# A change to a kernel

A Trainium2 kernel in raw Bass. Each change is traced through the code before it is run; then its result is given, and at the end why.

## The inputs

From the reference program:

~~~python
kernel_name = 'mk_macaron_d1_jaxref_r8_86c20f'
_drawn_inputs = setup_inputs
def setup_inputs(seed: int=0):
    np.random.seed(seed)
    _w = jnp.asarray
    def _L0_attn_setup():
        import jax, jax.numpy as jnp
        import numpy as np
        H = 512
        D = H // 4
        key = jax.random.key(seed)
        k1, k2, k3, k4, k5 = jax.random.split(key, 5)
        x = jax.random.normal(k1, (4, 512, H), dtype=jnp.float32)
        s_in = 1.0 / np.sqrt(H)
        Wqkv = jax.random.normal(k2, (H, 3 * D), dtype=jnp.float32) * s_in
        bqkv = jax.random.normal(k3, (3 * D,), dtype=jnp.float32) * 0.01
        Wo = jax.random.normal(k4, (D, H), dtype=jnp.float32) * (1.0 / np.sqrt(D))
        bo = jax.random.normal(k5, (H,), dtype=jnp.float32) * 0.01
        return {'x': x, 'Wqkv': Wqkv, 'bqkv': bqkv, 'Wo': Wo, 'bo': bo}
    _L0_attn_in = _L0_attn_setup()
    def _L0_ffn_setup():
        import jax, jax.numpy as jnp
        import numpy as np
        DIM = 512
        INTER = 128
        E = 16
        GROUPS = 4
        LIM = 2
        K = 2
        SHARED_INTER = 2 * INTER
        SCALE = 1.0
        key = jax.random.key(seed)
        ks = jax.random.split(key, 16)
        def n(k, shape, s=0.02):
            return jax.random.normal(k, shape, jnp.float32) * s
        return {'x': jax.random.normal(ks[0], (1, 256, DIM), jnp.float32), 'router_w': n(ks[1], (DIM, E)), 'router_b': n(ks[2], (E,)), 'router_bias': n(ks[3], (E,), 1.0), 'ew1': n(ks[4], (E, DIM, INTER)), 'eb1': n(ks[5], (E, INTER)), 'ew2': n(ks[6], (E, DIM, INTER)), 'eb2': n(ks[7], (E, INTER)), 'ew3': n(ks[8], (E, INTER, DIM)), 'eb3': n(ks[9], (E, DIM)), 'sw1': n(ks[10], (DIM, SHARED_INTER)), 'sb1': n(ks[11], (SHARED_INTER,)), 'sw2': n(ks[12], (DIM, SHARED_INTER)), 'sb2': n(ks[13], (SHARED_INTER,)), 'sw3': n(ks[14], (SHARED_INTER, DIM)), 'sb3': n(ks[15], (DIM,))}
    _L0_ffn_in = _L0_ffn_setup()
    _d = {'L0_attn_x': _L0_attn_in['x'], 'L0_attn_Wqkv': _L0_attn_in['Wqkv'], 'L0_attn_bqkv': _L0_attn_in['bqkv'], 'L0_attn_Wo': _L0_attn_in['Wo'], 'L0_attn_bo': _L0_attn_in['bo'], 'L0_ffn_router_w': _L0_ffn_in['router_w'], 'L0_ffn_router_b': _L0_ffn_in['router_b'], 'L0_ffn_router_bias': _L0_ffn_in['router_bias'], 'L0_ffn_ew1': _L0_ffn_in['ew1'], 'L0_ffn_eb1': _L0_ffn_in['eb1'], 'L0_ffn_ew2': _L0_ffn_in['ew2'], 'L0_ffn_eb2': _L0_ffn_in['eb2'], 'L0_ffn_ew3': _L0_ffn_in['ew3'], 'L0_ffn_eb3': _L0_ffn_in['eb3'], 'L0_ffn_sw1': _L0_ffn_in['sw1'], 'L0_ffn_sb1': _L0_ffn_in['sb1'], 'L0_ffn_sw2': _L0_ffn_in['sw2'], 'L0_ffn_sb2': _L0_ffn_in['sb2'], 'L0_ffn_sw3': _L0_ffn_in['sw3'], 'L0_ffn_sb3': _L0_ffn_in['sb3']}
    _x0 = _d['L0_attn_x']
    _d['L0_attn_x'] = jax.random.normal(jax.random.fold_in(jax.random.key(seed), 1), (4, 512, 512), dtype=_x0.dtype)
    del _x0
    return _d
def setup_inputs(seed=0):
    import zlib
    import numpy as np
    out = dict(_drawn_inputs(seed))
    spreads = {}
    factors = {'L0_attn_bqkv': 5.206,
     'L0_attn_bo': 5.815,
     'L0_ffn_router_w': 8.0,
     'L0_ffn_router_b': 198.504,
     'L0_ffn_eb1': 8.0,
     'L0_ffn_eb2': 8.0,
     'L0_ffn_sb1': 33.4,
     'L0_ffn_sb2': 32.104}
    for name, (base, spread) in spreads.items():
        noise = np.random.default_rng([zlib.crc32(name.encode()), seed]).standard_normal(out[name].shape)
        drawn = base * np.exp(spread * noise) if base else spread * noise
        out[name] = jnp.asarray(drawn.astype(out[name].dtype))
    for name, factor in factors.items():
        out[name] = (out[name] * factor).astype(out[name].dtype)
    return out
~~~

## The kernel

This version passes the check below. Parts that the changes do not touch are left out, as marked.

~~~python
import concourse.bass as bass
from concourse import mybir
from contextlib import ExitStack
P = 128
D = 512
KC = D // P
T = 2048
NT = T // P
G = 4
GT = NT // G
GW = GT * P
E = 16
EG = 4
TOPK = 2
FI = 128
SI = 256
SF = SI // P
HD = 128
EPS = 1e-5
SCALE = float(HD) ** -0.5
# ... lines 21 to 26 stand in the diff
C_REV16 = C_B + NBP
C_REV4 = C_REV16 + 16
C_THR = C_REV4 + 4
C_TK = C_THR + 16
# ... lines 31 to 37 stand in the diff
C_RBIAS = C_RB + 16
NKEEP = C_RBIAS + 16
# ... lines 40 to 46 stand in the diff
            return ctx.enter_context(nc.sbuf_tensor(name, shape, dt))
# ... lines 48 to 58 stand in the diff
        b12 = sb("b12", [P, 2 * FI], BF16)
        b3 = sb("b3", [P, D], BF16)
# ... lines 61 to 65 left out
        gates = sb("gates", [P, TOPK, NT])
# ... lines 67 to 81 left out
        xn = sb("xn", [P, 2, D])
        xT = sb("xT", [P, 3, KC, GW])
# ... lines 84 to 89 stand in the diff
        qT, kT = work[:, 2048:2560], work[:, 2560:3072]
# ... lines 91 to 96 left out
        slot_i, r_i, b_i = (a.bitcast(I32) for a in r32[3:6])
        sh_z = work[:, 4608:5632].rearrange("p (s n) -> p s n", s=2)
# ... lines 99 to 115 stand in the diff
        bn_s = sem("tile_stats_ready")
# ... lines 117 to 121 left out
        xn_out = [sem(f"xn_stored{n}") for n in range(7)]
        tr_s = sem("transposed")
        trc_s = sem("transposed_copied")
        logit_s = sem("logits_done")
# ... lines 126 to 131 stand in the diff
        lb_s = sem("router_exp_in")
# ... lines 133 to 142 left out
        gT_s, gTc_s = sem("block_transposed"), sem("block_transposed_copied")
        egu_s, esilu_s, eh_s = sem("block_gate_up"), sem("block_silu"), sem("block_h")
        ehT_s, ehTc_s = sem("block_h_transposed"), sem("block_h_transposed_copied")
        ed_s, yo_s = sem("block_down"), sem("block_out_ready")
# ... lines 147 to 154 left out
        def before_scores(g):
            return ("f1", g - 1) if 1 <= g < G - 1 else None
        def beside_softmax(g):
            return ("a", g + 1) if g < G - 1 else ("f1", G - 2)
        fills = [("f0", g, i) for g in range(G) for i in range(GT)] + [("a", 0, i) for i in range(GT)]
        for g in range(G):
            if before_scores(g):
                fills += [(*before_scores(g), i) for i in range(GT)]
            for i in range(GT):
# ... lines 164 to 169 stand in the diff
            return [n for n in range(j) if XN_AT[n] == XN_AT[j]]
        def stores_from(slot, tiles):
            return sum(XN_AT[n] == slot and LN_TILE[n][0] != "a" for n in tiles)
        BN_AT = {("f0", g): (g + 1) * GT for g in range(G)} | {("a", g): NT + (g + 1) * GT for g in range(2)}
# ... lines 174 to 179 stand in the diff
        ring_count = lambda l, b, s: b * (16 // RING) + (ring_base(l, s) - s * (16 // RING))
        places = [shared[:, n * 1024:(n + 1) * 1024] for n in range(2)] + [work[:, 3584 + n * 1024:4608 + n * 1024] for n in range(2)]
# ... lines 182 to 189 left out
        def _(sp):
            def load_results(l, t):
                n = l * NT + t
                if t == 0:
                    for s in range(RING):
                        sp.wait_ge(put_s[s], ring_base(l + 1, s))
                    sp.wait_ge(zadd_s, NT * (l + 1))
                before = [m for m in range(n) if YIN_AT[m] == YIN_AT[n]]
                if before:
                    sp.wait_ge(comb_s, before[-1] + 1)
                yv = y_d[l].rearrange("(k t p) n -> t p k n", k=TOPK, p=P)
# ... lines 201 to 217 stand in the diff
            for l in range(2):
                for t in range(NT):
                    load_results(l, t)
        @block.gpsimd
        def _(pool):
# ... lines 223 to 225 left out
            def shared_part(l, g):
                u = SH(l, g)
# ... lines 228 to 233 stand in the diff
                    t = g * GT + i
                    pool.wait_ge(zc_s, u * GT + i + 1)
                    pool.tensor_tensor(x[:, t, :], x[:, t, :], sh_z[:, i % 2, :], ALU.add).then_inc(zadd_s, 1)
            last_token, last_result = pool.to_reg(T - 1), pool.to_reg(TOPK * T - 1)
            def gather(l, b, s):
                pool.tensor_copy(gi[:, s:s + 1], gidx[:, bass.ds(b, 1)]).then_inc(gi_s, 1)
                pool.wait_ge(gi_s, b + (l * NB + 1))
# ... lines 241 to 292 left out
        def _(act):
            def copy_T(kind, g, i):
                k = TR_AT[kind, g, i]
                act.wait_ge(tr_s, k + 1)
                if kind == "p":
                    dst = pT[:, i % 2, :, :]
# ... lines 299 to 304 stand in the diff
                nc.scalar.activation(dst, bank[k % 2][:, :].rearrange("p (c n) -> p c n", c=KC), ACT.Copy).then_inc(trc_s, 1)
# ... lines 306 to 330 stand in the diff
                act.wait_ge(qkv_s, 3 * g + n + 1)
                if n < 2:
                    nc.scalar.activation([qT, kT][n], bank[3 + n][:, :], ACT.Identity, bias=keep[:, C_BQKV + n:C_BQKV + n + 1]).then_inc(qkvc_s, 1)
                else:
                    nc.scalar.activation(v, bank[5][:, :].rearrange("p (t n) -> p t n", t=GT), ACT.Copy).then_inc(qkvc_s, 1)
# ... lines 336 to 363 left out
            def router_exp(l):
                act.wait_ge(lb_s, l + 1)
                nc.scalar.activation(work[:, 0:NT * E], work[:, 0:NT * E], ACT.Exp).then_inc(ex_s, 1)
# ... lines 367 to 376 stand in the diff
                    for s in range(2):
# ... lines 378 to 392 stand in the diff
            for g in range(G):
# ... lines 394 to 399 left out
            for t in range(NT):
                act.wait_ge(comb_s, NT + t + 1)
                act.dma_start(out[t * P:(t + 1) * P, :], x[:, t, :]).then_inc(out_s, 16)
# ... lines 403 to 423 stand in the diff
                fill_T(kind, g, i)
                flush()
                if kind != "a":
                    waiting.append((int(kind[1]), g, i))
            def flush():
                while waiting:
                    router(*waiting.pop())
# ... lines 431 to 443 stand in the diff
                def down(i, f):
# ... lines 445 to 465 stand in the diff
                flush()
# ... lines 467 to 472 stand in the diff
                ohr = work[:, 0:2048].bitcast(BF16)
                obv = work[:, 2048:2048 + 48 * 32].bitcast(BF16)
                pe.wait_ge(onehot_s, l + 1)
                for n in range(TOPK * NT):
                    ins = pe.matmul(bank[0][:, 0:2 * NBP], ohr[:, n * P:(n + 1) * P], obv[:, n * 2 * NBP:(n + 1) * 2 * NBP],
                                    start=(n == 0), stop=(n == TOPK * NT - 1))
                ins.then_inc(table_s, 1)
            def qkv(g, n):
# ... lines 481 to 492 left out
                for i in range(GT):
# ... lines 494 to 496 left out
                    ins = pe.matmul(bank[5][:, i * P:(i + 1) * P], sel_bv[:, :], b12[:, 0:HD], start=False, stop=True)
                ins.then_inc(qkv_s, 1)
            def scores(g, i):
# ... lines 500 to 503 left out
                pe.matmul(bank[3 + i % 2][:, :], qT[:, i * P:(i + 1) * P], kT, start=True, stop=True).then_inc(sc_s, 1)
# ... lines 505 to 511 stand in the diff
            def pv(g, i):
                n = g * GT + i
                pe.wait_ge(trc_s, TR_AT["p", g, i] + 1)
# ... lines 515 to 517 left out
                for t in range(GT):
                    ins = pe.matmul(bank[6][:, 0:P], v[:, t, :], pT[:, i % 2, t, :], start=(t == 0), stop=(t == GT - 1))
# ... lines 520 to 551 left out
            def block_T(l, b, r):
# ... lines 553 to 559 stand in the diff
            def experts_of(b, n):
                _, ids = nc.values_load_multi_w_load_instructions(eid[0:1, bass.ds(b + EIDS, n)], engines=(mybir.EngineType.PE,),
                                                                  min_val=0, max_val=E - 1)
                return ids
            def block_gate_up(l, b, s, e):
                pe.wait_ge(gTc_s, b + (l * NB + 1))
                if not (l == 0 and isinstance(b, int) and b < 2):
# ... lines 567 to 574 stand in the diff
                if not (l == 0 and isinstance(b, int) and b == 0):
                    pe.wait_ge(ehTc_s, b + l * NB)
                pe.transpose(bank[5][:, 0:P], e_h[:, s, :], ident).then_inc(ehT_s, 1)
            def block_down(l, b, s, e):
                pe.wait_ge(ehTc_s, b + (l * NB + 1))
                if not (l == 0 and isinstance(b, int) and b < 2):
# ... lines 581 to 592 stand in the diff
                    if not (isinstance(b, int) and b == NB - 1):
                        block_T(l, b + 1, r)
                    if e_before is not None:
                        block_down(l, b - 1, 1 - s, e_before)
                    block_h_T(l, b, s)
                turn = 3 * RING
                first = (NB - 1) % turn
# ... lines 600 to 609 left out
                ids = experts_of(NB - 2, 2)
# ... lines 611 to 621 stand in the diff
            shared_part(0, 2)
# ... lines 623 to 638 left out
        def _(ve):
            steps = [0]
            def settle(ins):
                steps[0] += 1
                ins.then_inc(vstep, 1)
                ve.wait_ge(vstep, steps[0])
            def kc(c, n):
                return keep[:, c:c + n]
            def combine(l, t):
# ... lines 648 to 650 left out
                settle(ve.scalar_tensor_tensor(out=x[:, t, :], in0=y[:, 0, :], scalar=gates[:, 0, t:t + 1],
# ... lines 652 to 657 stand in the diff
                elif kind == "a":
# ... lines 659 to 661 left out
                ve.bn_stats(st6[:, kind == "a", i, :], x[:, g * GT + i, :]).then_inc(bn_s, 1)
# ... lines 663 to 669 left out
            def stats(kind, g):
                for i in range(GT):
                    tile_stats(kind, g, i)
                group_stats(kind, g)
            def normalize(kind, g, i):
                n = LN_ORDER.index((kind, g))
                j = LN_AT[kind, g, i]
                if i == 0:
                    ve.wait_ge(rstd_s, n + 1)
                if slot_before(j):
                    ve.wait_ge(tr_s, TR_AT[LN_TILE[slot_before(j)[-1]]] + 1)
                    ve.wait_ge(xn_out[XN_AT[j]], 16 * stores_from(XN_AT[j], range(j)))
                ve.tensor_scalar(xn_slots[XN_AT[j]], x[:, g * GT + i, :], mv[:, n, i, 0:1], rstd[:, n, i:i + 1], ALU.subtract,
                                 ALU.mult).then_inc(xn_s, 1)
            def attention(g):
# ... lines 685 to 688 left out
                def add(i):
# ... lines 690 to 694 left out
                    ve.scalar_tensor_tensor(out=x[:, t, :], in0=bank[7][:, :], scalar=rinv[:, i:i + 1], in1=x[:, t, :],
                                            op0=ALU.mult, op1=ALU.add).then_inc(att_s, 1)
# ... lines 697 to 713 stand in the diff
                    if i:
                        add(i - 1)
                        tile_stats("f1", g, i - 1)
                add(GT - 1)
                tile_stats("f1", g, GT - 1)
# ... lines 719 to 728 left out
            NE = NT * E
            A = [work[:, n * NE:(n + 1) * NE] for n in range(8)]
            te = lambda a: a.rearrange("p (t e) -> p t e", e=E)
            S3 = [P, NT, E]
            def route_choose(l):
                lg, tmp, sc, ms = A[0], A[1], A[2], A[3]
                oh = [A[4], A[5]]
# ... lines 736 to 742 stand in the diff
                settle(ve.tensor_reduce(red, te(lg), AX.X, ALU.add))
# ... lines 744 to 759 left out
                for k in range(TOPK):
                    first_max(te(oh[k]), te(ms), te(tmp), red, rev16, S3)
                    settle(ve.tensor_tensor(tmp, oh[k], sc, ALU.mult))
# ... lines 763 to 769 stand in the diff
                oh = [A[4], A[5]]
# ... lines 771 to 774 left out
                slot = te(A[1])
# ... lines 776 to 835 left out
            def block_h(l, b, s):
                ve.wait_ge(esilu_s, b + (l * NB + 1))
# ... lines 838 to 844 stand in the diff
                    ve.wait_ge(put_s[r], ring_count(l, b, r))
                ve.tensor_copy(yo[:, r, :], bank[6 + r % 2][:, :]).then_inc(yo_s, 1)
# ... lines 847 to 867 stand in the diff
# ... lines 868 to 871 left out
            raw = once(S_B12, 2 * FI + D)
            NR = 2 * FI + D
            hi = work[:, 4608:4608 + NR // 2].bitcast(BF16)
            mid = work[:, 5120:5120 + NR // 2].bitcast(BF16)
            acc = work[:, 1280:1280 + NR]
            settle(ve.tensor_copy(hi, raw))
# ... lines 878 to 898 stand in the diff
# ... lines 899 to 906 left out
            for g in range(G):
# ... lines 908 to 913 stand in the diff
# ... lines 914 to 916 left out
def kernel(**inputs):
# ... lines 918 to 922 left out
    keep = np.zeros((P, NKEEP), f32)
# ... lines 924 to 933 left out
    part = np.full(P, -1)
# ... lines 935 to 941 stand in the diff
    keep[:, C_RB:C_RB + E] = a["ffn_router_b"]
# ... lines 943 to 954 left out
    both = np.stack([a["ffn_ew1"], a["ffn_ew2"]], axis=2)
    arrays = {
        "x_in": a["attn_x"].reshape(T, D),
# ... lines 958 to 964 stand in the diff
# ... lines 965 to 970 left out
    ins = [nc.dram_tensor(k, v.shape, mybir.dt.from_np(v.dtype), kind="ExternalInput").ap() for k, v in arrays.items()]
# ... lines 972 to 975 left out
~~~

## The check

Each version is built for the chip and then run in the instruction-level simulator with its race detector on. The run must end, and the outputs must be finite and agree with the reference within bounds. A version can fail by a data race, a semaphore race, a deadlock, NaN or inf, wrong values, a read of memory that it has not written, or a refusal by the build. The simulator fills memory that was never written with NaN and refuses most reads of bytes that still belong to an earlier tile.

## Change 1, to the kernel above

~~~diff
--- before.py
+++ after.py
@@ -21,6 +21,7 @@
 NB = (TOPK * T + E * (P - 1)) // P
 NBP = NB + 1
 RING = 4
+WS = 32.0
 LOW = -3.0e38
 OUTSIDE = 1 << 20
 C_ID, C_R, C_B = 0, 128, 256
@@ -31,7 +32,8 @@
 C_P = C_TK + 32
 C_EMOD = C_P + 1
 C_MASK = C_EMOD + 1
-C_SB1 = C_MASK + 3
+C_MASK3 = C_MASK + 3
+C_SB1 = C_MASK3 + 3
 C_SB2 = C_SB1 + 2
 C_BQKV = C_SB2 + 2
 C_RB = C_BQKV + 3
@@ -40,7 +42,7 @@
 S_TRI, S_SELS, S_SELV, S_B12, S_B3 = 0, 128, 256, 384, 640
 NONCE = S_B3 + D
 def macaron_kernel(nc, x_in, keep_in, once_in, rw_in, w12_in, w3_in, sw12_in, sw3_in, wqkv_in, wo_in, bo_in, out):
-    F32, BF16, I32, U32 = mybir.dt.float32, mybir.dt.bfloat16, mybir.dt.int32, mybir.dt.uint32
+    F32, F16, BF16, I32, U32 = mybir.dt.float32, mybir.dt.float16, mybir.dt.bfloat16, mybir.dt.int32, mybir.dt.uint32
     ALU, ACT, AX = mybir.AluOpType, mybir.ActivationFunctionType, mybir.AxisListType
     with ExitStack() as ctx:
         def sb(name, shape, dt=F32):
@@ -48,11 +50,11 @@
         def sem(name):
             return ctx.enter_context(nc.semaphore(name))
         bank = [ctx.enter_context(nc.psum_tensor(f"bank{i}", [P, 512], F32)) for i in range(8)]
-        w12 = sb("w12", [P, KC, E * 2 * FI])
+        w12 = sb("w12", [P, KC * E * 2 * FI])
         w3 = sb("w3", [P, E * D])
-        sw12 = sb("sw12", [P, KC, 2 * SI])
-        sw3 = sb("sw3", [P, SF, D])
-        rw = sb("rw", [P, KC, E])
+        sw12 = sb("sw12", [P, KC, 2, 2 * SI], F16)
+        sw3 = sb("sw3", [P, SF, 2, D], F16)
+        rw = sb("rw", [P, KC, 2, E], F16)
         keep = sb("keep", [P, NKEEP])
         bo = sb("bo", [P, D])
         x = sb("x", [P, NT, D])
@@ -84,6 +86,21 @@
         shared = sb("shared", [P, 4 * 512])
         work = sb("work", [P, 5888])
         sh_h = shared[:, 0:1024].rearrange("p (f n) -> p f n", f=SF)
+        sh_p = [shared[:, 1536:2048].bitcast(F16).rearrange("p (v n) -> p v n", v=2),
+                shared[:, 0:512].bitcast(F16).rearrange("p (v n) -> p v n", v=2)]
+        xTp = xT[:, :, :, :].rearrange("p s c n -> p (s c n)").bitcast(F16).rearrange("p (s c v n) -> p s c v n", s=3, c=KC, v=2)
+        PIECE = 512
+        flat = [w12[:, n * PIECE:(n + 1) * PIECE] for n in range(KC * E * 2 * FI // PIECE)]
+        flat += [w3[:, n * PIECE:(n + 1) * PIECE] for n in range(E * D // PIECE)]
+        NP = len(flat)
+        PIECES_1, PIECES_2 = 16, 16
+        W12_FIRST = 16
+        raw_at = flat[2:] + [xn[:, n, :] for n in range(2)]
+        w12p = w12[:, :].bitcast(F16).rearrange("p (c m) -> p c m", c=KC)
+        w3p = w3[:, :].bitcast(F16)
+        raw_sw12 = w12[:, 0:KC * 2 * SI].rearrange("p (c n) -> p c n", c=KC)
+        raw_sw3 = w12[:, 2048:2048 + SF * D].rearrange("p (f n) -> p f n", f=SF)
+        raw_rw = w12[:, 3072:3072 + KC * E].rearrange("p (c n) -> p c n", c=KC)
         sh_u = shared[:, 1024:1536]
         wqkv = work[:, 0:1536].rearrange("p (c n) -> p c n", c=KC)
         wo = work[:, 1536:2048]
@@ -99,17 +116,17 @@
         ex1 = xT[:, 1, :, :].rearrange("p c n -> p (c n)")
         ex2 = xT[:, 2, :, :].rearrange("p c n -> p (c n)")
         xg = work[:, 2048:4096].rearrange("p (s n) -> p s n", s=RING)
-        xgT = ex1[:, 0:1024].rearrange("p (s c n) -> p s c n", s=2, c=KC)
+        xgT = ex1[:, 0:1024].bitcast(F16).rearrange("p (s c v n) -> p s c v n", s=2, c=KC, v=2)
         yo = ex2[:, :].rearrange("p (s n) -> p s n", s=RING)
         e_silu = ex1[:, 1024:1280].rearrange("p (s n) -> p s n", s=2)
         e_h = ex1[:, 1280:1536].rearrange("p (s n) -> p s n", s=2)
-        e_hT = ex1[:, 1536:1792].rearrange("p (s n) -> p s n", s=2)
+        e_hT = ex1[:, 1536:1792].bitcast(F16).rearrange("p (s v n) -> p s v n", s=2, v=2)
         xn_slots = [xn[:, n, :] for n in range(2)] + [work[:, 2048 + n * D:2048 + (n + 1) * D] for n in range(5)]
         ident = keep[:, C_ID:C_ID + P]
         xn_d = [nc.dram_tensor(f"xn_d{l}", [T, D], F32) for l in range(2)]
         y_d = [nc.dram_tensor(f"y_d{l}", [TOPK * T, D], F32) for l in range(2)]
         keep_in_s, once_s, rw_s, x_s = sem("keep_loaded"), sem("once_loaded"), sem("rw_loaded"), [sem(f"x_loaded{g}") for g in range(G)]
-        sw12_s, sw3_s, w12_s, w3_s = sem("sw12_loaded"), sem("sw3_loaded"), sem("w12_loaded"), sem("w3_loaded")
+        sw12_s, sw3_s, w12_s, w3_s = sem("sw12_loaded"), sem("sw3_loaded"), [sem(f"w12_loaded{n}") for n in range(2)], sem("w3_loaded")
         attw_s, bo_in_s = sem("attn_weights_loaded"), sem("attn_bias_loaded")
         bo_s = sem("attn_bias_added")
         consts_s = sem("consts_ready")
@@ -126,6 +143,10 @@
         gu_s = sem("shared_gate_up_done")
         shact_s = sem("shared_act_done")
         shmul_s = sem("shared_mul_done")
+        shhi_s, shlo_s = sem("shared_high_parts"), sem("shared_low_parts")
+        trlo_s = sem("transposed_low_parts")
+        whi_s, wlo_s = sem("weights_high_parts"), sem("weights_low_parts")
+        glo_s, ehhi_s = sem("block_low_parts"), sem("block_h_high_parts")
         z_s = sem("shared_out_done")
         zc_s = sem("shared_out_copied")
         zadd_s = sem("shared_added")
@@ -164,6 +185,7 @@
                 fills += [("p", g, i), (*beside_softmax(g), i)]
         fills += [("f1", G - 1, i) for i in range(GT)]
         TR_AT = {key: n for n, key in enumerate(fills)}
+        lows = lambda n: sum(key[0] in ("f0", "f1") for key in fills[:n + 1])
         LN_TILE = {n: key for key, n in LN_AT.items()}
         XN_AT = [j % len(xn_slots) if j < NT else j % 2 for j in range(GT * len(LN_ORDER))]
         def slot_before(j):
@@ -174,6 +196,27 @@
         BN_AT |= {("f1", g): NT + 2 * GT + min(g + 1, 2) * GT + (g + 1) * GT for g in range(G)}
         BN_AT |= {("a", g + 2): BN_AT["f1", g] for g in range(2)}
         XT_SLOT = {("f0", g): g % 3 for g in range(G)} | {("a", g): 2 for g in range(G)} | {("f1", g): g % 3 for g in range(G)}
+        SPLITS = [(raw_rw, rw[:, :, 0, :], rw[:, :, 1, :])]
+        SPLITS += [(raw_sw12[:, c, :], sw12[:, c, 0, :], sw12[:, c, 1, :]) for c in range(KC)]
+        SPLITS += [(raw_sw3[:, f, :], sw3[:, f, 0, :], sw3[:, f, 1, :]) for f in range(SF)]
+        SMALL = len(SPLITS)
+        for n in range(NP):
+            width = 2 * FI if n < KC * E * 2 * FI // PIECE else D
+            parts = flat[n].bitcast(F16).rearrange("p (e v n) -> p e v n", v=2, n=width)
+            SPLITS += [(raw_at[n].rearrange("p (e n) -> p e n", n=width), parts[:, :, 0, :], parts[:, :, 1, :])]
+        def weights_ready(eng, n):
+            if n == 0:
+                eng.wait_ge(rw_s, 16)
+            elif n == 1:
+                eng.wait_ge(sw12_s, 16)
+            elif n == 1 + KC:
+                eng.wait_ge(sw3_s, 16)
+            elif n == SMALL:
+                eng.wait_ge(w12_s[0], 16)
+            elif n == SMALL + W12_FIRST:
+                eng.wait_ge(w12_s[1], 16)
+            elif n == SMALL + KC * E * 2 * FI // PIECE - 2:
+                eng.wait_ge(w3_s, 48)
         share = lambda tiles, m: list(tiles)[m * len(tiles) // (2 * SF):(m + 1) * len(tiles) // (2 * SF)]
         SH = lambda l, g: l * G + g
         ring_base = lambda l, s: 16 * l * ((NB - s + RING - 1) // RING)
@@ -201,17 +244,24 @@
                 sp.dma_start(yin[YIN_AT[n]], yv[t]).then_inc(yin_s[YIN_AT[n]], 16)
             xv = x_in.rearrange("(t p) n -> p t n", p=P)
             sp.dma_start(x[:, 0:GT, :], xv[:, 0:GT, :]).then_inc(x_s[0], 16)
-            sp.dma_start(rw[:, :, :], rw_in).then_inc(rw_s, 16)
-            sp.dma_start(sw12[:, :, :], sw12_in).then_inc(sw12_s, 16)
+            sp.dma_start(raw_rw, rw_in).then_inc(rw_s, 16)
+            sp.dma_start(raw_sw12, sw12_in).then_inc(sw12_s, 16)
             sp.dma_start(work[:, 0:NONCE], once_in).then_inc(once_s, 16)
             sp.dma_start(x[:, GT:2 * GT, :], xv[:, GT:2 * GT, :]).then_inc(x_s[1], 16)
-            sp.dma_start(sw3[:, :, :], sw3_in).then_inc(sw3_s, 16)
+            sp.dma_start(raw_sw3, sw3_in).then_inc(sw3_s, 16)
             sp.dma_start(bo[:, :], bo_in).then_inc(bo_in_s, 16)
             for g in range(2, G):
                 sp.dma_start(x[:, g * GT:(g + 1) * GT, :], xv[:, g * GT:(g + 1) * GT, :]).then_inc(x_s[g], 16)
             sp.wait_ge(trc_s, NT)
-            sp.dma_start(w12[:, :, :], w12_in).then_inc(w12_s, 16)
-            sp.dma_start(w3[:, :], w3_in).then_inc(w3_s, 16)
+            sp.wait_ge(wlo_s, SMALL)
+            n12, head = KC * E * 2 * FI, W12_FIRST * PIECE
+            sp.dma_start(w12[:, 2 * PIECE:2 * PIECE + head], w12_in[:, 0:head]).then_inc(w12_s[0], 16)
+            sp.dma_start(w12[:, 2 * PIECE + head:], w12_in[:, head:n12 - 2 * PIECE]).then_inc(w12_s[1], 16)
+            sp.dma_start(w3[:, 0:2 * PIECE], w12_in[:, n12 - 2 * PIECE:]).then_inc(w3_s, 16)
+            sp.dma_start(w3[:, 2 * PIECE:], w3_in[:, 0:E * D - 2 * PIECE]).then_inc(w3_s, 16)
+            for slot in range(2):
+                sp.wait_ge(xn_out[slot], 16 * stores_from(slot, range(NT)))
+            sp.dma_start(xn[:, :, :].rearrange("p s n -> p (s n)"), w3_in[:, E * D - 2 * PIECE:]).then_inc(w3_s, 16)
             sp.wait_ge(index_s, 1)
             sp.dma_start(wqkv, wqkv_in).then_inc(attw_s, 16)
             sp.dma_start(wo, wo_in).then_inc(attw_s, 16)
@@ -228,6 +278,8 @@
                 for f in range(SF):
                     pool.wait_ge(shact_s, u * 2 * SF + 2 * f + 2)
                     pool.tensor_tensor(sh_h[:, f, :], sh_h[:, f, :], sh_u, ALU.mult).then_inc(shmul_s, 1)
+                    pool.wait_ge(shhi_s, u * SF + f + 1)
+                    pool.tensor_tensor(sh_p[f][:, 1, :], sh_h[:, f, :], sh_p[f][:, 0, :], ALU.subtract).then_inc(shlo_s, 1)
                 if g == G - 1:
                     first_gathers(l)
                 for i in range(GT):
@@ -299,6 +351,8 @@
                 else:
                     dst = xT[:, XT_SLOT[kind, g], :, i * P:(i + 1) * P]
                 if kind in ("f0", "f1"):
+                    dst = xTp[:, XT_SLOT[kind, g], :, 0, i * P:(i + 1) * P]
+                if kind in ("f0", "f1"):
                     t = g * GT + i
                     slot = XN_AT[LN_AT[kind, g, i]]
                     act.dma_start(xn_d[int(kind[1])][t * P:(t + 1) * P, :], xn_slots[slot]).then_inc(xn_out[slot], 16)
@@ -306,25 +360,32 @@
             def shared_part(l, g, beside_gate_up=(), beside_down=()):
                 u = SH(l, g)
                 beside_down = list(beside_down)
+                def high_part(f):
+                    act.wait_ge(shmul_s, u * SF + f + 1)
+                    nc.scalar.activation(sh_p[f][:, 0, :], sh_h[:, f, :], ACT.Copy).then_inc(shhi_s, 1)
                 for m in range(2 * SF):
                     act.wait_ge(gu_s, u * 2 * SF + m + 1)
                     f = m // 2
                     if m % 2 == 0:
                         if u:
                             act.wait_ge(z_s, u * GT)
-                        nc.scalar.activation(sh_h[:, f, :], bank[3][:, :], ACT.Silu, bias=keep[:, C_SB1 + f:C_SB1 + f + 1]).then_inc(shact_s, 1)
+                        nc.scalar.activation(sh_h[:, f, :], bank[3][:, :], ACT.Silu, bias=keep[:, C_SB1 + f:C_SB1 + f + 1],
+                                             scale=1.0 / WS).then_inc(shact_s, 1)
                     else:
                         if u or f:
                             act.wait_ge(shmul_s, u * SF + f)
                         nc.scalar.activation(sh_u, bank[4][:, :], ACT.Identity, bias=keep[:, C_SB2 + f:C_SB2 + f + 1]).then_inc(shact_s, 1)
                     for tile in share(beside_gate_up, m):
                         copy_T(*tile)
+                    if m == 2:
+                        high_part(0)
+                high_part(1)
                 for i in range(GT):
                     n = u * GT + i
                     act.wait_ge(z_s, n + 1)
                     if n >= 2:
                         act.wait_ge(zadd_s, n - 1)
-                    nc.scalar.activation(sh_z[:, i % 2, :], bank[6 + i % 2][:, :], ACT.Copy, scale=0.5).then_inc(zc_s, 1)
+                    nc.scalar.activation(sh_z[:, i % 2, :], bank[6 + i % 2][:, :], ACT.Copy, scale=0.5 / (WS * WS)).then_inc(zc_s, 1)
                     if beside_down:
                         copy_T(*beside_down.pop(0))
             def attn_copies(g, n):
@@ -367,10 +428,10 @@
             def block_act(l, b, s):
                 q = l * NB + b
                 act.wait_ge(egu_s, q + 1)
-                nc.scalar.activation(e_silu[:, s, :], bank[3 + s][:, 0:FI], ACT.Silu).then_inc(esilu_s, 1)
+                nc.scalar.activation(e_silu[:, s, :], bank[3 + s][:, 0:FI], ACT.Silu, scale=1.0 / WS).then_inc(esilu_s, 1)
             def block_copy_T(l, b, s):
                 act.wait_ge(gT_s, b + (l * NB + 1))
-                nc.scalar.activation(xgT[:, s, :, :], bank[s][:, :].rearrange("p (c n) -> p c n", c=KC), ACT.Copy).then_inc(gTc_s, 1)
+                nc.scalar.activation(xgT[:, s, :, 0, :], bank[s][:, :].rearrange("p (c n) -> p c n", c=KC), ACT.Copy).then_inc(gTc_s, 1)
             def experts(l):
                 block_copy_T(l, 0, 0)
                 with act.Fori(0, NB - 1, 2) as b:
@@ -378,15 +439,29 @@
                         block_act(l, b + s, s)
                         block_copy_T(l, b + (s + 1), 1 - s)
                 block_act(l, NB - 1, 0)
+            def high_parts(first, n):
+                for j in range(first, first + n):
+                    weights_ready(act, j)
+                    if j >= SMALL + 2:
+                        act.wait_ge(wlo_s, j - 1)
+                    nc.scalar.activation(SPLITS[j][1], SPLITS[j][0], ACT.Copy, scale=WS).then_inc(whi_s, 1)
             act.dma_start(keep[:, :], keep_in).then_inc(keep_in_s, 16)
             act.wait_ge(keep_in_s, 16)
-            for i in range(GT):
+            for i in range(2):
                 copy_T("f0", 0, i)
+            high_parts(0, 1)
+            for i in range(2, GT):
+                copy_T("f0", 0, i)
+            high_parts(1, SMALL - 1)
+            act.wait_ge(consts_s, 1)
             shared_part(0, 0, [("f0", g, i) for g in (1, 2) for i in range(GT)], [("f0", 3, i) for i in range(GT)])
             router_exp(0)
             shared_part(0, 1)
+            high_parts(SMALL, PIECES_1)
             shared_part(0, 2)
+            high_parts(SMALL + PIECES_1, PIECES_2)
             shared_part(0, 3)
+            high_parts(SMALL + PIECES_1 + PIECES_2, NP - PIECES_1 - PIECES_2)
             experts(0)
             for i in range(GT):
                 copy_T("a", 0, i)
@@ -403,21 +478,31 @@
             act.wait_ge(out_s, 16 * NT)
         @block.tensor
         def _(pe):
+            def bank_free(k):
+                if k >= 2:
+                    pe.wait_ge(trc_s, k - 1)
+                    if lows(k - 2):
+                        pe.wait_ge(trlo_s, lows(k - 2))
+            def product(o, lhs, rhs, start, stop):
+                for l_part, r_part in ((0, 0), (0, 1), (1, 0)):
+                    ins = pe.matmul(o, lhs(l_part), rhs(r_part), start=start and l_part + r_part == 0, stop=stop and l_part == 1)
+                return ins
             def fill_T(kind, g, i):
                 k = TR_AT[kind, g, i]
                 pe.wait_ge(xn_s, LN_AT[kind, g, i] + 1)
-                if k >= 2:
-                    pe.wait_ge(trc_s, k - 1)
+                bank_free(k)
                 for c in range(KC):
                     ins = pe.transpose(bank[k % 2][:, c * P:(c + 1) * P], xn_slots[XN_AT[LN_AT[kind, g, i]]][:, c * P:(c + 1) * P], ident)
                 ins.then_inc(tr_s, 1)
             def router(l, g, i):
                 kind = f"f{l}"
                 t = g * GT + i
-                pe.wait_ge(trc_s, TR_AT[kind, g, i] + 1)
+                pe.wait_ge(trlo_s, lows(TR_AT[kind, g, i]))
+                if t == 0 and l == 0:
+                    pe.wait_ge(wlo_s, 1)
                 for c in range(KC):
-                    ins = pe.matmul(bank[2][:, t * E:(t + 1) * E], xT[:, XT_SLOT[kind, g], c, i * P:(i + 1) * P], rw[:, c, :],
-                                    start=(c == 0), stop=(c == KC - 1))
+                    ins = product(bank[2][:, t * E:(t + 1) * E], lambda v: xTp[:, XT_SLOT[kind, g], c, v, i * P:(i + 1) * P],
+                                  lambda v: rw[:, c, v, :], c == 0, c == KC - 1)
                 ins.then_inc(logit_s, 1)
             waiting = []
             def fill(kind, g, i):
@@ -431,13 +516,17 @@
             def shared_part(l, g, beside_gate_up=(), beside_down=()):
                 u = SH(l, g)
                 beside_down = list(beside_down)
-                src = xT[:, XT_SLOT[f"f{l}", g], :, :]
+                src = xTp[:, XT_SLOT[f"f{l}", g], :, :, :]
+                pe.wait_ge(trlo_s, lows(TR_AT[f"f{l}", g, GT - 1]))
+                if u == 0:
+                    pe.wait_ge(wlo_s, 1 + KC)
                 for m in range(2 * SF):
                     if u * 2 * SF + m >= 2:
                         pe.wait_ge(shact_s, u * 2 * SF + m - 1)
                     col = (m // 2) * P + (m % 2) * SI
                     for c in range(KC):
-                        ins = pe.matmul(bank[3 + m % 2][:, :], sw12[:, c, col:col + P], src[:, c, :], start=(c == 0), stop=(c == KC - 1))
+                        ins = product(bank[3 + m % 2][:, :], lambda v: sw12[:, c, v, col:col + P], lambda v: src[:, c, v, :],
+                                      c == 0, c == KC - 1)
                     ins.then_inc(gu_s, 1)
                     for tile in share(beside_gate_up, m):
                         fill(*tile)
@@ -445,21 +534,23 @@
                     n = u * GT + i
                     o = bank[6 + i % 2][:, :]
                     if f == 0:
-                        pe.wait_ge(shmul_s, u * SF + 1)
                         if n >= 2:
                             pe.wait_ge(zc_s, n - 1)
                         if l and g == 0 and i == 1:
                             pe.wait_ge(att_s, NT)
                         pe.matmul(o, sel_sb3[:, :], b3[:, :], start=True, stop=False)
-                    else:
-                        pe.wait_ge(shmul_s, u * SF + 2)
-                    ins = pe.matmul(o, sh_h[:, f, i * P:(i + 1) * P], sw3[:, f, :], start=False, stop=(f == SF - 1))
+                    lhs, rhs = sh_p[f][:, :, i * P:(i + 1) * P], sw3[:, f, :, :]
+                    pe.wait_ge(shhi_s, u * SF + f + 1)
+                    pe.matmul(o, lhs[:, 0, :], rhs[:, 0, :], start=False, stop=False)
+                    pe.matmul(o, lhs[:, 0, :], rhs[:, 1, :], start=False, stop=False)
+                    pe.wait_ge(shlo_s, u * SF + f + 1)
+                    ins = pe.matmul(o, lhs[:, 1, :], rhs[:, 0, :], start=False, stop=(f == SF - 1))
                     if f == SF - 1:
                         ins.then_inc(z_s, 1)
                         if beside_down:
                             fill(*beside_down.pop(0))
                 if u == 0:
-                    pe.wait_ge(sw3_s, 16)
+                    pe.wait_ge(wlo_s, SMALL)
                     pe.wait_ge(consts_s, 1)
                 for i, f in ((0, 0), (1, 0), (0, 1), (1, 1), (2, 0), (2, 1), (3, 0), (3, 1)):
                     down(i, f)
@@ -467,6 +558,7 @@
             def prefix(l):
                 chosen = work[:, 4480:4608].bitcast(BF16)
                 pe.wait_ge(chosen_s, l + 1)
+                pe.wait_ge(trlo_s, NT * (l + 1))
                 pe.matmul(bank[0][:, 0:NT * E], tri[:, :], chosen, start=True, stop=True)
                 pe.matmul(bank[1][:, 0:NT * E], ones[:, :], chosen, start=True, stop=True).then_inc(prefix_s, 1)
             def table(l):
@@ -505,7 +597,7 @@
             def probs_T(g, i):
                 k = TR_AT["p", g, i]
                 pe.wait_ge(exp_s, g * GT + i + 1)
-                pe.wait_ge(trc_s, k - 1)
+                bank_free(k)
                 for t in range(GT):
                     ins = pe.transpose(bank[k % 2][:, t * P:(t + 1) * P], prob[:, i % 2, t * P:(t + 1) * P], ident)
                 ins.then_inc(tr_s, 1)
@@ -553,7 +645,7 @@
                 s = r % 2
                 pe.wait_ge(got_s[r], ring_count(l, b, r) + 16)
                 if not (l == 0 and isinstance(b, int) and b < 2):
-                    pe.wait_ge(gTc_s, b + (l * NB - 1))
+                    pe.wait_ge(glo_s, b + (l * NB - 1))
                 for c in range(KC):
                     ins = pe.transpose(bank[s][:, c * P:(c + 1) * P], xg[:, r, c * P:(c + 1) * P], ident)
                 ins.then_inc(gT_s, 1)
@@ -567,8 +659,13 @@
                     pe.wait_ge(eh_s, b + (l * NB - 1))
                 o = bank[3 + s][:, 0:2 * FI]
                 pe.matmul(o, eoh[:, bass.ds(b, 1)].to_broadcast([P, P]), b12[:, :], start=True, stop=False)
+                weights = lambda c, v: w12p[:, c, bass.ds(e * (4 * FI) + v * 2 * FI, 2 * FI)]
                 for c in range(KC):
-                    ins = pe.matmul(o, xgT[:, s, c, :], w12[:, c, bass.ds(e * (2 * FI), 2 * FI)], start=False, stop=(c == KC - 1))
+                    pe.matmul(o, xgT[:, s, c, 0, :], weights(c, 0), start=False, stop=False)
+                    pe.matmul(o, xgT[:, s, c, 0, :], weights(c, 1), start=False, stop=False)
+                pe.wait_ge(glo_s, b + (l * NB + 1))
+                for c in range(KC):
+                    ins = pe.matmul(o, xgT[:, s, c, 1, :], weights(c, 0), start=False, stop=(c == KC - 1))
                 ins.then_inc(egu_s, 1)
             def block_h_T(l, b, s):
                 pe.wait_ge(eh_s, b + (l * NB + 1))
@@ -581,12 +678,11 @@
                     pe.wait_ge(yo_s, b + (l * NB - 1))
                 o = bank[6 + s][:, :]
                 pe.matmul(o, eoh[:, bass.ds(b, 1)].to_broadcast([P, P]), b3[:, :], start=True, stop=False)
-                pe.matmul(o, e_hT[:, s, :], w3[:, bass.ds(e * D, D)], start=False, stop=True).then_inc(ed_s, 1)
+                product(o, lambda v: e_hT[:, s, v, :], lambda v: w3p[:, bass.ds(e * (2 * D) + v * D, D)], False, True).then_inc(ed_s, 1)
             def experts(l):
                 pe.wait_ge(index_s, l + 1)
                 if l == 0:
-                    pe.wait_ge(w12_s, 16)
-                    pe.wait_ge(w3_s, 16)
+                    pe.wait_ge(wlo_s, SMALL + NP)
                 block_T(l, 0, 0)
                 def step(b, s, r, e, e_before):
                     block_gate_up(l, b, s, e)
@@ -611,11 +707,9 @@
                 step(NB - 1, 0, None, ids[1], ids[0])
                 block_down(l, NB - 1, 0, ids[1])
             pe.wait_ge(keep_in_s, 16)
-            pe.wait_ge(rw_s, 16)
             for i in range(GT):
                 fill("f0", 0, i)
             flush()
-            pe.wait_ge(sw12_s, 16)
             shared_part(0, 0, [("f0", g, i) for g in (1, 2) for i in range(GT)], [("f0", 3, i) for i in range(GT)])
             shared_part(0, 1)
             prefix(0)
@@ -652,6 +746,18 @@
                                                in1=x[:, t, :], op0=ALU.mult, op1=ALU.add))
                 ve.scalar_tensor_tensor(out=x[:, t, :], in0=y[:, 1, :], scalar=gates[:, 1, t:t + 1],
                                         in1=x[:, t, :], op0=ALU.mult, op1=ALU.add).then_inc(comb_s, 1)
+            def low_part(kind, g, i):
+                k = TR_AT[kind, g, i]
+                ve.wait_ge(trc_s, k + 1)
+                to = xTp[:, XT_SLOT[kind, g], :, :, i * P:(i + 1) * P]
+                ve.tensor_tensor(to[:, :, 1, :], bank[k % 2][:, :].rearrange("p (c n) -> p c n", c=KC), to[:, :, 0, :],
+                                 ALU.subtract).then_inc(trlo_s, 1)
+            def low_parts(first, n):
+                for j in range(first, first + n):
+                    weights_ready(ve, j)
+                    ve.wait_ge(whi_s, j + 1)
+                    w, high, low = SPLITS[j]
+                    ve.scalar_tensor_tensor(out=low, in0=w, scalar=WS, in1=high, op0=ALU.mult, op1=ALU.subtract).then_inc(wlo_s, 1)
             def tile_stats(kind, g, i):
                 if kind == "f0":
                     ve.wait_ge(x_s[g], 16)
@@ -697,17 +803,23 @@
                 if before_scores(g):
                     normalize(*before_scores(g), 0)
                     normalize(*before_scores(g), 1)
+                    low_part(*before_scores(g), 0)
+                    low_part(*before_scores(g), 1)
                 row_max(0)
                 row_max(1)
                 if before_scores(g):
                     normalize(*before_scores(g), 2)
                     normalize(*before_scores(g), 3)
+                    low_part(*before_scores(g), 2)
+                    low_part(*before_scores(g), 3)
                 normalize(*beside_softmax(g), 0)
                 for i in range(GT):
                     if i + 2 < GT:
                         row_max(i + 2)
                     if i + 1 < GT:
                         normalize(*beside_softmax(g), i + 1)
+                    if beside_softmax(g)[0] != "a":
+                        low_part(*beside_softmax(g), i)
                     if g + 2 < G:
                         combine(0, (g + 2) * GT + i)
                         tile_stats("a", g + 2, i)
@@ -736,7 +848,8 @@
                 red = s16[:, 0:16]
                 gm, gk, gt_, g1 = (A[6][:, 64 * n:64 * n + 64].rearrange("p (t j) -> p t j", j=EG) for n in range(4))
                 ve.wait_ge(logit_s, (l + 1) * NT)
-                settle(ve.tensor_tensor(te(lg), te(bank[2][:, 0:NE]), kc(C_RB, E).unsqueeze(1).to_broadcast(S3), ALU.add))
+                settle(ve.scalar_tensor_tensor(out=te(lg), in0=te(bank[2][:, 0:NE]), scalar=1.0 / WS,
+                                               in1=kc(C_RB, E).unsqueeze(1).to_broadcast(S3), op0=ALU.mult, op1=ALU.add))
                 settle(ve.tensor_reduce(red, te(lg), AX.X, ALU.max))
                 ve.tensor_tensor(te(lg), te(lg), red.unsqueeze(2).to_broadcast(S3), ALU.subtract).then_inc(lb_s, 1)
                 ve.wait_ge(ex_s, l + 1)
@@ -763,7 +876,7 @@
                     settle(ve.tensor_reduce(red, te(tmp), AX.X, ALU.add))
                     if k == 0:
                         settle(ve.scalar_tensor_tensor(out=ms, in0=oh[0], scalar=LOW, in1=ms, op0=ALU.mult, op1=ALU.add))
-                    settle(ve.tensor_scalar(gates[:, k, :], red, 0.5, None, ALU.mult))
+                    settle(ve.tensor_scalar(gates[:, k, :], red, 0.5 / (WS * WS), None, ALU.mult))
                 chosen = work[:, 4480:4608].bitcast(BF16)
                 ve.tensor_tensor(chosen, oh[0], oh[1], ALU.add).then_inc(chosen_s, 1)
             def route_slots(l):
@@ -838,7 +951,15 @@
                 ve.tensor_tensor(e_h[:, s, :], e_silu[:, s, :], bank[3 + s][:, FI:2 * FI], ALU.mult).then_inc(eh_s, 1)
             def block_hT(l, b, s):
                 ve.wait_ge(ehT_s, b + (l * NB + 1))
-                ve.tensor_copy(e_hT[:, s, :], bank[5][:, 0:P]).then_inc(ehTc_s, 1)
+                settle_step(ve.tensor_copy(e_hT[:, s, 0, :], bank[5][:, 0:P]), l, b)
+                ve.tensor_tensor(e_hT[:, s, 1, :], bank[5][:, 0:P], e_hT[:, s, 0, :], ALU.subtract).then_inc(ehTc_s, 1)
+            def settle_step(ins, l, b):
+                ins.then_inc(ehhi_s, 1)
+                ve.wait_ge(ehhi_s, b + (l * NB + 1))
+            def block_low(l, b, s):
+                ve.wait_ge(gTc_s, b + (l * NB + 1))
+                ve.tensor_tensor(xgT[:, s, :, 1, :], bank[s][:, :].rearrange("p (c n) -> p c n", c=KC), xgT[:, s, :, 0, :],
+                                 ALU.subtract).then_inc(glo_s, 1)
             def block_out(l, b, r):
                 ve.wait_ge(ed_s, b + (l * NB + 1))
                 if not (l == 0 and isinstance(b, int) and b < RING):
@@ -847,21 +968,35 @@
             def experts(l):
                 def step(b, r):
                     block_h(l, b, r % 2)
+                    if not (isinstance(b, int) and b == NB - 1):
+                        block_low(l, b + 1, (r + 1) % 2)
                     if not (isinstance(b, int) and b == 0):
                         block_out(l, b - 1, (r - 1) % RING)
                     block_hT(l, b, r % 2)
-                first = 2 * RING - 1
+                first = 2 * RING - 2
+                last = (NB - 1 - first) // RING * RING + first
+                block_low(l, 0, 0)
                 for b in range(first):
                     step(b, b % RING)
-                assert (NB - first) % RING == 0
-                with ve.Fori(0, (NB - first) // RING) as n:
+                with ve.Fori(0, (last - first) // RING) as n:
                     b = n * RING + first
                     for u in range(RING):
                         step(b + u, (first + u) % RING)
+                for b in range(last, NB):
+                    step(b, b % RING)
                 block_out(l, NB - 1, (NB - 1) % RING)
             stats("f0", 0)
             for i in range(GT):
                 normalize("f0", 0, i)
+            low_part("f0", 0, 0)
+            low_part("f0", 0, 1)
+            low_parts(0, 1)
+            low_part("f0", 0, 2)
+            low_part("f0", 0, 3)
+            low_parts(1, KC)
+            stats("f0", 1)
+            for i in range(GT):
+                normalize("f0", 1, i)
             once = lambda c, n: work[:, c:c + n]
             ve.wait_ge(once_s, 16)
             ve.wait_ge(keep_in_s, 16)
@@ -878,21 +1013,37 @@
             settle(ve.tensor_tensor(raw, raw, hi, ALU.subtract))
             settle(ve.tensor_copy(mid, raw))
             settle(ve.tensor_tensor(raw, raw, mid, ALU.subtract))
-            m = [keep[:, C_MASK + n:C_MASK + n + 1] for n in range(3)]
-            settle(ve.tensor_scalar(acc, hi, m[0], None, ALU.mult))
-            settle(ve.scalar_tensor_tensor(out=acc, in0=mid, scalar=m[1], in1=acc, op0=ALU.mult, op1=ALU.add))
-            settle(ve.scalar_tensor_tensor(out=acc, in0=raw, scalar=m[2], in1=acc, op0=ALU.mult, op1=ALU.add))
+            for m, c in ((C_MASK, slice(0, 2 * FI)), (C_MASK3, slice(2 * FI, NR))):
+                m = [keep[:, m + n:m + n + 1] for n in range(3)]
+                settle(ve.tensor_scalar(acc[:, c], hi[:, c], m[0], None, ALU.mult))
+                settle(ve.scalar_tensor_tensor(out=acc[:, c], in0=mid[:, c], scalar=m[1], in1=acc[:, c], op0=ALU.mult, op1=ALU.add))
+                settle(ve.scalar_tensor_tensor(out=acc[:, c], in0=raw[:, c], scalar=m[2], in1=acc[:, c], op0=ALU.mult, op1=ALU.add))
             settle(ve.tensor_copy(b12[:, :], acc[:, 0:2 * FI]))
-            ve.tensor_copy(b3[:, :], acc[:, 2 * FI:NR]).then_inc(consts_s, 1)
-            for g in range(1, G):
-                stats("f0", g)
-                for i in range(GT):
-                    normalize("f0", g, i)
+            settle(ve.tensor_copy(b3[:, :], acc[:, 2 * FI:NR]))
+            ve.tensor_scalar(kc(C_SB2, SF), kc(C_SB2, SF), WS, None, ALU.mult).then_inc(consts_s, 1)
+            low_parts(1 + KC, SF)
+            low_part("f0", 1, 0)
+            low_part("f0", 1, 1)
+            stats("f0", 2)
+            for i in range(GT):
+                normalize("f0", 2, i)
+            low_part("f0", 1, 2)
+            low_part("f0", 1, 3)
+            stats("f0", 3)
+            for i in range(GT):
+                low_part("f0", 2, i)
+            for i in range(GT):
+                normalize("f0", 3, i)
+            for i in range(GT):
+                low_part("f0", 3, i)
             for s in range(2, len(xn_slots)):
                 ve.wait_ge(xn_out[s], 16 * stores_from(s, range(NT)))
             route_choose(0)
+            low_parts(SMALL, PIECES_1)
             route_slots(0)
+            low_parts(SMALL + PIECES_1, PIECES_2)
             route_index(0)
+            low_parts(SMALL + PIECES_1 + PIECES_2, NP - PIECES_1 - PIECES_2)
             experts(0)
             for i in range(GT):
                 combine(0, i)
@@ -908,6 +1059,9 @@
                 attention(g)
             for i in range(GT):
                 normalize("f1", G - 1, i)
+                if i:
+                    low_part("f1", G - 1, i - 1)
+            low_part("f1", G - 1, GT - 1)
             route_choose(1)
             route_slots(1)
             route_index(1)
@@ -935,7 +1089,8 @@
     part[:3 * E] = np.arange(3 * E) // E
     part[3 * E:3 * E + 6] = np.arange(6) % 3
     for n in range(3):
-        keep[:, C_MASK + n] = part == n
+        keep[:, C_MASK + n] = (part == n) * np.where(p < 3 * E, WS, 1)
+        keep[:, C_MASK3 + n] = (part == n) * WS * WS
     keep[:, C_SB1:C_SB1 + 2] = a["ffn_sb1"].reshape(SF, P).T
     keep[:, C_SB2:C_SB2 + 2] = a["ffn_sb2"].reshape(SF, P).T
     keep[:, C_BQKV:C_BQKV + 3] = a["attn_bqkv"].reshape(3, HD).T
@@ -958,7 +1113,7 @@
         "keep_in": keep,
         "once_in": once,
         "rw_in": chunks(a["ffn_router_w"]),
-        "w12_in": both.reshape(E, KC, P, 2 * FI).transpose(2, 1, 0, 3).reshape(P, KC, E * 2 * FI),
+        "w12_in": both.reshape(E, KC, P, 2 * FI).transpose(2, 1, 0, 3).reshape(P, KC * E * 2 * FI),
         "w3_in": a["ffn_ew3"].transpose(1, 0, 2).reshape(P, E * D),
         "sw12_in": chunks(np.concatenate([a["ffn_sw1"], a["ffn_sw2"]], axis=1)),
         "sw3_in": chunks(a["ffn_sw3"]),
~~~

### Trace

1. Hunks in order.
 - Constants: `WS = 32.0`, `C_MASK3`, `F16`.
 - Buffers: `w12` becomes flat; `sw12`, `sw3`, `rw` become fp16 high/low pairs.
 - Views: `sh_p`, `xTp`, `flat`, `raw_at`, `w12p`, `w3p`, `raw_*`; `xgT` and `e_hT` become fp16 pairs.
 - Semaphores: `w12_s` becomes two; new `shhi_s`, `shlo_s`, `trlo_s`, `whi_s`, `wlo_s`, `glo_s`, `ehhi_s`.
 - `lows`, `SPLITS`, `weights_ready`.
 - SP: raw weights go into `w12`/`w3`/`xn`.
 - Pool: low part of `sh_h`. ACT: high parts and scales.
 - PE: three products per old product, `bank_free`, new waits.
 - VE: `low_part`, `low_parts`, `block_low`, two-step `block_hT`, new loop bounds, reordered start, bias masks.
 - Host: masks and the `w12_in` shape.

2. Sizes. KC*E*2*FI = 16384 columns make 32 pieces; E*D = 8192 make 16. `NP` = 48 = 16+16+16, and `SMALL` = 1+4+2 = 7. sw12 holds 4*2*512 fp16, the bytes of 4*512 fp32; sw3 and rw likewise. No new SBUF buffer appears.

3. Where does each raw piece land? `raw_at[n]` is `flat[n+2]`, the last two in `xn`. The DMAs put source 0..8191 at w12[1024:9216], 8192..15359 at w12[9216:], 15360..16383 at w3[0:1024], w3 source 0..7167 at w3[1024:], and the final 1024 in `xn`. All 48 pieces match. `weights_ready` waits at pieces 0, 16 and 30; piece 30 is the first raw piece in `w3`, and its wait is for all 48.

4. Can a split overwrite raw data still needed? Piece n writes `flat[n]`, which held raw piece n-2. ACT waits `wlo_s` >= j-1, so low part j-2 has finished; VE did that after `whi_s` >= j-1. For j=9 the wait is 8, covering index 7, piece 0. Pieces 0 and 1 write over old `raw_sw12`; their `w12_s[0]` DMA followed `sp.wait_ge(wlo_s, SMALL)`.

5. Is `xn` free for raw data? SP first has `trc_s` >= 16, so all 16 transposes are done, and waits for both slots' stores. VE overwrites `xn` only after `experts(0)`, and its low parts, each after ACT's high part, precede that.

6. Layout of converted weights. A w12 piece becomes (2 experts, 2 parts, 256): 512 fp16 per expert, 8192 per c. `e*(4*FI)+v*2*FI` addresses this, with maximum end 15*512+256+256 = 8192. A w3 piece is one expert, 1024 fp16; `e*(2*D)+v*D` ends at 16384.

7. Scales. Gate sums carry 32 and Silu scales by 1/32 with an unscaled sb1. Up carries 32, with sb2 multiplied by 32 before `consts_s`, which ACT now waits on. h carries 32; the down product carries 1024 and b3's mask is 1024. Copy scale 0.5/1024 and gates 0.5/1024 undo it. b12's expert rows carry 32 and the attention rows 1. Logits are scaled by 1/32 before `C_RB` is added. The name `p` in the mask line is defined in left-out code. Two fp16 parts with only low*low dropped keep nearly fp32 accuracy at these magnitudes.

8. Shared aliasing: `sh_p[1]` lies on `sh_h[:,0]`. ACT writes it after `shmul_s` >= 2u+2. Pool issues low part 0 before multiply 1; the Trainium skill's GPSIMD page says each core finishes its share of one instruction before starting the next, so completion of multiply 1 covers low part 0. ACT's own `high_part(0)` was met through `shhi_s`. The next unit's Silu waits `z_s` >= u*GT, after PE has read both parts. Pool's RAW on `sh_h` passes through `shmul_s` and `shhi_s`. All Pool operands are SBUF.

9. Could the aliased 1536:2048 hit result loads? Place 1 covers 1024:2048, which already includes `sh_u`, and loads wait for all `zadd_s`. ACT writes `sh_u` in a unit before `sh_p[0]`, so the same ordering covers it. Declarations in the left-out lines are not judged.

10. Transposed low parts. `bank_free(k)` asks for copy k-2 and low part k-2. VE's low parts run f0 0..3, then f1 0..3, as in `fills`. Is there a first-layer cycle? Fill 1 flushes router 0, needing `trlo_s` 1 and `wlo_s` 1. ACT copies 0 and 1, then makes high part 0; VE does lows 0 and 1, then weight low 0. It closes. VE then makes sw12 lows, normalises f0 group 1 (slots 4,5,6,0) and reaches `consts_s`, needing nothing from ACT after its `consts_s` wait. Copies 4 and 5 follow m=0, 6 and 7 follow m=1, neither needing Pool. Stats 3 precede low(2,0), before ACT's `high_part(0)` needs Pool. Group 3 is normalised before its fills beside down.

11. Is there a cycle between weights and routing? First weight lows follow `route_choose(0)`, and ACT reached `router_exp(0)` earlier. Second lows need ACT past shared unit 2, which PE issues after `prefix(0)`, available after `route_choose(0)`. `route_index(0)` precedes the last lows, while ACT's last highs come after unit 3. PE's experts wait for `wlo_s` 55, produced in full.

12. Attention. Before row maxima, VE's low parts wait only for copies of tiles it has normalised; beside softmax, low(i) follows row_max(i+2) and normalize(i+1). Fills that reuse its bank wait later. The PE and ACT attention loops are partly left out, and this is the main residual deadlock risk.

13. Expert loop: NB = 6128//128 = 47. `first` = 6, `last` = (46-6)//4*4+6 = 46, ten trips cover 6..45, and 46 is static with no `block_low(47)`. Ring remainders are (6+u)%4. The old assertion is unnecessary because of the static tail.

14. First trips: VE low(0), PE gate(0) after `glo_s` 1, ACT silu(0), VE h(0); PE T(1), ACT copy(1), VE low(1); PE h_T(0), VE hT(0). Gate(1) then has `glo_s` 2. Middle b=20: T(20) waits `glo_s` 19, low of block 18, which used the same bank. The last gate waits 47. In layer 1 each count is offset by 47.

15. `block_hT` writes high, waits on `ehhi_s`, then writes low. The Trainium skill warns that a VE read-after-write is unsafe without a semaphore; this wait supplies it. `ehTc_s` moves to the second read of bank 5, protecting PE's next transpose. VE takes one PSUM input and writes SBUF, which is legal.

16. Could fp16 overflow inject inf? Normalised x, weights times 32 and h times 32 on real tokens stay far below 65504. Padding rows holding stale `xg` could grow, but each token is its own matmul output row. Whether those rows are cleared is in left-out code.

17. Forecast: no certain fault. The riskiest access is writing split pieces over raw ones, closed by `act.wait_ge(wlo_s, j - 1)` with `ve.wait_ge(whi_s, j + 1)`. Residual risks are a left-out attention order and padding rows. The version is expected to pass.

Verdict before the run: it passes the check (chance of passing: 77 in 100).

### Result

The version passed the check.

## Why change 1 passed

A near version failed with a semaphore race:

~~~text
SemaphoreRace: DVE (I-8619) waits for semaphore $109 w12_loaded >= 16, which can be met by SP (I-63) (incremented it to 16) and also by SP (I-64) (incremented it to 32): on hardware the wait may pass after either.
~~~

From that version to this one:

~~~diff
--- before.py
+++ after.py
@@ -127,5 +127,5 @@
         y_d = [nc.dram_tensor(f"y_d{l}", [TOPK * T, D], F32) for l in range(2)]
         keep_in_s, once_s, rw_s, x_s = sem("keep_loaded"), sem("once_loaded"), sem("rw_loaded"), [sem(f"x_loaded{g}") for g in range(G)]
-        sw12_s, sw3_s, w12_s, w3_s = sem("sw12_loaded"), sem("sw3_loaded"), sem("w12_loaded"), sem("w3_loaded")
+        sw12_s, sw3_s, w12_s, w3_s = sem("sw12_loaded"), sem("sw3_loaded"), [sem(f"w12_loaded{n}") for n in range(2)], sem("w3_loaded")
         attw_s, bo_in_s = sem("attn_weights_loaded"), sem("attn_bias_loaded")
         bo_s = sem("attn_bias_added")
@@ -213,7 +213,7 @@
                 eng.wait_ge(sw3_s, 16)
             elif n == SMALL:
-                eng.wait_ge(w12_s, 16)
+                eng.wait_ge(w12_s[0], 16)
             elif n == SMALL + W12_FIRST:
-                eng.wait_ge(w12_s, 32)
+                eng.wait_ge(w12_s[1], 16)
             elif n == SMALL + KC * E * 2 * FI // PIECE - 2:
                 eng.wait_ge(w3_s, 48)
@@ -256,6 +256,6 @@
             sp.wait_ge(wlo_s, SMALL)
             n12, head = KC * E * 2 * FI, W12_FIRST * PIECE
-            sp.dma_start(w12[:, 2 * PIECE:2 * PIECE + head], w12_in[:, 0:head]).then_inc(w12_s, 16)
-            sp.dma_start(w12[:, 2 * PIECE + head:], w12_in[:, head:n12 - 2 * PIECE]).then_inc(w12_s, 16)
+            sp.dma_start(w12[:, 2 * PIECE:2 * PIECE + head], w12_in[:, 0:head]).then_inc(w12_s[0], 16)
+            sp.dma_start(w12[:, 2 * PIECE + head:], w12_in[:, head:n12 - 2 * PIECE]).then_inc(w12_s[1], 16)
             sp.dma_start(w3[:, 0:2 * PIECE], w12_in[:, n12 - 2 * PIECE:]).then_inc(w3_s, 16)
             sp.dma_start(w3[:, 2 * PIECE:], w3_in[:, 0:E * D - 2 * PIECE]).then_inc(w3_s, 16)
~~~

The easiest place to break is the arrival of the raw expert weights. SP issues the `w12` transfer in two pieces back to back, with no wait between them. ACT and VE must start splitting at `n == SMALL`, once only the first 16 pieces are in place.

In the near version both DMAs incremented one `w12_s`, and the consumers waited for 16 and then 32. The message names DVE I-8619 waiting for `w12_loaded >= 16`, which SP I-63 or I-64 can meet. The Trainium skill's DMA page gives the mechanism: each engine posts its own +1, two DMAs in flight finish in no fixed order, and an intermediate count does not say whose bytes have landed. A count of 16 could therefore mix increments of both while part of `w12[:, 2 * PIECE:2 * PIECE + head]` is stale.

Here `w12_s[0]` counts only the head and `w12_s[1]` only the rest, and each is awaited at its full 16, by `eng.wait_ge(w12_s[0], 16)` and `eng.wait_ge(w12_s[1], 16)`. The three DMAs on `w3_s` may share it because the only wait printed is for 48, the total of all three. The rule comes from the message and the DMA page. No chip run was made.

The trace in hindsight. The forecast was right. Steps 3, 4 and 5 carried it: the 48 raw pieces, the two-piece lag and the freeing of `xn` recount correctly, as do the 47 blocks and ten trips of step 13.

The near failure's point was touched only in passing. Step 3 lists the waits at pieces 0, 16 and 30 and notes that the third is for all 48, but never says why the first two need separate semaphores. Step 17 named the overwriting of raw pieces as the riskiest access instead.

Step 12 rested on left-out attention lines, step 16 on unseen padding rows, and step 9 left declarations in the left-out lines unjudged; the run met no deadlock, NaN or race there.

To carry over. When one load is split into several DMAs so that consumers can start on the first part, give each part that is awaited separately its own semaphore; a shared one is sound only for a wait on the full total of all of them, or where each increment that a wait does not count is ordered after that wait or after the increments that it counts.
